# A change to a kernel

A Trainium2 kernel in raw Bass. Each change is traced through the code before it is run; then its result is given, and at the end why.

## The inputs

The reference program's inputs, by name, type and shape:

~~~text
x: float32 [8, 56, 128]
ctx_1024: float32 [8, 1500, 128]
g_xattn: float32 [1]
g_ffn: float32 [1]
L0_xattn_w_q: float32 [128, 1024]
L0_xattn_w_k: float32 [128, 1024]
L0_xattn_w_v: float32 [128, 1024]
L0_xattn_w_o: float32 [1024, 128]
L0_ffn_router_w: float32 [128, 14]
L0_ffn_rms_w: float32 [14, 128]
L0_ffn_w1: float32 [14, 128, 256]
L0_ffn_w2: float32 [14, 256, 128]
L0_ffn_rms_w_s: float32 [2, 128]
L0_ffn_w1_s: float32 [2, 128, 256]
L0_ffn_w2_s: float32 [2, 256, 128]
~~~

## The kernel

This version passes the check below. Parts that the changes do not touch are left out, as marked.

~~~python
from contextlib import ExitStack
import concourse.bass as bass
from concourse import mybir
FP32 = mybir.dt.float32
FP32R = mybir.dt.float32r
BF16 = mybir.dt.bfloat16
INT32 = mybir.dt.int32
ACT = mybir.ActivationFunctionType
ALU = mybir.AluOpType
AX = mybir.AxisListType
B, Q, D = 8, 56, 128
KEYS = 1500
HEADS, HEAD = 16, 64
INNER = HEADS * HEAD
ROUTED, SHARED, HIDDEN = 14, 2, 256
EXPERTS = ROUTED + SHARED
TOKENS = B * Q
P = 128
PAIRS = B // 2
ROWS = 2 * Q
SLOT = 64
BANK = 512
KC = 12
KP = KEYS // KC
CHUNKS = INNER // P
GROUPS = HEADS // 4
SCALE = HEAD ** -0.5
MASKED = -10000.0
LN_EPS = 1e-5
RMS_EPS = 1.1920929e-07
GATE_EPS = 1e-9
MASK_FACTOR = 25.0
SCORE_LIMIT = 4900.0
CTX_COLS = KEYS * D // P
GUARD_LIMIT = SCORE_LIMIT ** 2 / (2 * SCALE ** 2 * D * P)
def head_of(group, i):
    return 8 * (group // 2) + 2 * i + group % 2
RING_JOBS = (
    ["A0", "A1"] + [f"K{s}" for s in range(4)] + ["A2", "A3"]
    + [f"K{s}" for s in range(4, 8)] + ["xnT"] + [f"K{s}" for s in range(8, HEADS)]
    + [f"M{g}" for g in range(GROUPS)]
)
for _t in range(PAIRS):
    RING_JOBS += [f"P{_t}.{half}" for half in range(2)]
    RING_JOBS += [f"C{_t}.{bb}.{odd}" for bb in range(2) for odd in range(2)]
RING_BANKS = 4
WARM_PRODUCTS = 38
SPLIT_PRODUCTS = 4
LAST_PRODUCTS = 6
FIRST_PRODUCTS = 6
FOLD_PRODUCTS = 10
WHOLE = [0, 1, 2, EXPERTS - 1]
PARTED = [e for e in range(EXPERTS) if e not in WHOLE]
FULL_SLOTS = 8
PART_SLOTS = 4
SPREAD = 3
GATE_GROUPS = [(3, 4), (4, 5), (5, 7), (7, ROUTED)]
GATE_ROWS = 32
CTX_SLOTS = 4
AHEAD = 6
G_HEAD_STEPS = 4
G_BATCH_STEPS = 1 + HEADS * G_HEAD_STEPS
DVE_MIX = f"C{PAIRS - 1}.0.1"
SPLIT_JOBS = [j for j in RING_JOBS if j[0] in "AP"]
ACT_JOBS = [j for j in RING_JOBS if j in SPLIT_JOBS or (j[0] == "C" and j != DVE_MIX)
            or j in ("K15", "M0", "M1") or (j[0] == "K" and int(j[1:]) % 2 == 0)]
DVE_JOBS = [j for j in RING_JOBS if j in SPLIT_JOBS or j not in ACT_JOBS]
STACK = SLOT + Q
def build(nc, A, out):
    ctx = ExitStack()
    with ctx:
        def sb(name, shape, dt=FP32):
            return ctx.enter_context(nc.sbuf_tensor(name, shape, dt))
        def pb(name, shape, dt=FP32):
            return ctx.enter_context(nc.psum_tensor(name, shape, dt))
        def sem(name):
            return ctx.enter_context(nc.semaphore(name))
        wkq_space = sb("wkq_space", [P, 2 * INNER])
        wkq = wkq_space[:, :].rearrange("p (n w c d) -> p n w c d", n=2, w=2, c=CHUNKS // 2)
        wvo_space = sb("wvo", [P, 2 * INNER])
        wvo = wvo_space[:, :].rearrange("p (w c d) -> p w c d", w=2, c=CHUNKS)
        wvT, wo = wvo[:, 0, :, :], wvo[:, 1, :, :]
        A_hi = sb("A_hi", [P, HEADS, D], FP32R)
        A_lo = sb("A_lo", [P, HEADS, D], FP32R)
        M = wkq_space[:, :].rearrange("p (h d) -> p h d", h=HEADS)
        x_space = sb("x_space", [P, PAIRS * D])
        x_rows = x_space[0:ROWS, :].rearrange("p (t d) -> p t d", t=PAIRS)
        xn_rows = sb("xn_rows", [ROWS, PAIRS, D])
        xnT = sb("xnT", [P, B, SLOT])
        ctx_head_space = sb("ctx_head", [P, B * D])
        ctx_head = ctx_head_space[0:STACK, :].rearrange("p (b d) -> p b d", b=B)
        ctx_headT = sb("ctx_headT", [P, B * Q])
        ctx_headT_hi = sb("ctx_headT_hi", [P, B * Q], FP32R)
        ctx_headT_lo = sb("ctx_headT_lo", [P, B * Q], FP32R)
        ctx_hi_space, ctx_lo_space = (sb(n, [P, B * D], FP32R) for n in ("ctx_hi", "ctx_lo"))
        ctx_hi, ctx_lo = (space[0:STACK, :].rearrange("p (b d) -> p b d", b=B)
                          for space in (ctx_hi_space, ctx_lo_space))
        ctx_space = sb("ctx_space", [P, CTX_SLOTS * CTX_COLS])
        ctx_all = ctx_space[:, :].rearrange("p (b c) -> p b c", b=CTX_SLOTS)
        gate_tiles = ctx_space[:, 0:(ROUTED - SPREAD) * TOKENS]            .rearrange("p (e n) -> p e n", e=ROUTED - SPREAD)
        keyproj = sb("keyproj", [P, HEADS, B * Q])
        probs = sb("probs", [P, 2, HEADS, SLOT])
        probs_hi_space, probs_lo_space = (sb(n, [P, HEADS // 2 * ROWS], FP32R)
                                          for n in ("probs_hi", "probs_lo"))
        probs_hi, probs_lo = (space[0:STACK, :].rearrange("p (c n) -> p c n", c=HEADS // 2)
                              for space in (probs_hi_space, probs_lo_space))
        mixT = sb("mixT", [P, HEADS, ROWS])
        square_junk = sb("square_junk", [P, CTX_COLS], BF16)
        ident = sb("ident", [P, P])
        mask = sb("mask", [P, Q], BF16)
        ident_mask = sb("ident_mask", [P, P], BF16)
        causal_all = sb("causal_all", [Q, KC, 5])
        row_max = sb("row_max", [P, HEADS])
        row_sum = sb("row_sum", [P, HEADS])
        row_inv = sb("row_inv", [P, HEADS])
        ln_stats = sb("ln_stats", [ROWS, PAIRS, 6])
        ln_mv = sb("ln_mv", [ROWS, PAIRS, 2])
        ln_var = sb("ln_var", [ROWS, PAIRS])
        ln_rstd = sb("ln_rstd", [ROWS, PAIRS])
        minus_half = sb("minus_half", [ROWS, PAIRS])
        columns = sb("columns", [P, EXPERTS + ROUTED + 2])
        rms_cols = columns[:, 0:EXPERTS]
        router_w = columns[:, EXPERTS:EXPERTS + ROUTED]
        gate_col = columns[:, EXPERTS + ROUTED:EXPERTS + ROUTED + 2]
        tanh_col = sb("tanh_col", [P, 2])
        guard_parts = sb("guard_parts", [P, GROUPS + B])
        guard_max = sb("guard_max", [P, 2])
        guard_pair = sb("guard_pair", [1, 2])
        guard_prod = sb("guard_prod", [1, 1])
        guard_ok = sb("guard_ok", [1, 1], INT32)
        x1 = sb("x1", [ROWS, PAIRS, D])
        w1_full = sb("w1_full", [P, HIDDEN])
        w1_hi, w1_lo = (sb(n, [P, EXPERTS, HIDDEN], FP32R) for n in ("w1_hi", "w1_lo"))
        w2_hi, w2_lo = (sb(n, [P, len(PARTED), 2, D], FP32R) for n in ("w2_hi", "w2_lo"))
        w2_whole = sb("w2_whole", [P, len(WHOLE), 2, D])
        stage_pair = sb("stage_pair", [P, SHARED * HIDDEN])
        stage_mix = mixT[:, :, :].rearrange("p h n -> p (h n)")[:, 0:INNER]
        stage_value, stage_out = (wvo_space[:, n * INNER:(n + 1) * INNER] for n in range(2))
        first_stages = [stage_mix, ctx_head_space, stage_value]
        second_stages = [stage_out, ctx_head_space, stage_value]
        def first_weights(e):
            if e < SHARED or e in (6, 7):
                stage, place = stage_pair, e % 2
            elif e < 6:
                stage, place = first_stages[0], e - SHARED
            else:
                stage, place = first_stages[e // 4 - 1], e % 4
            return stage[:, place * HIDDEN:(place + 1) * HIDDEN]
        def second_weights(e):
            stage, place = second_stages[PARTED.index(e) // 4], PARTED.index(e) % 4
            return stage[:, place * HIDDEN:(place + 1) * HIDDEN]
        h_base = sb("h_base", [ROWS, PAIRS])
        h_scale = sb("h_scale", [ROWS, PAIRS])
        ln2_var = sb("ln2_var", [ROWS, PAIRS])
        ln2_inv = sb("ln2_inv", [ROWS, PAIRS])
# ... lines 156 to 181 left out
        def lay(space, at, rows, n):
            return space[0:rows, at:at + n]
        x1T = xnT[:, :, :].rearrange("p b q -> p (b q)")[:, 0:TOKENS]
        gatesT = ctx_head_space[0:ROUTED, 0:TOKENS]
        gates_parts = ctx_headT_hi[0:2 * GATE_ROWS, :]
        spread = ctx_headT_lo[0:2 * GATE_ROWS, 0:SPREAD * P].rearrange("p (n m) -> p n m", n=SPREAD)
        result = ctx_headT
        key_space = keyproj[:, :, :].rearrange("p h n -> p (h n)")
        prob_space = probs[:, :, :, :].rearrange("p s h k -> p (s h k)")
        mix_space = mixT[:, :, :].rearrange("p h n -> p (h n)")
        g_ctx = lay(key_space, 0, KP, KC * D).rearrange("p (c d) -> p c d", c=KC)
        g_ctxT = lay(key_space, 1536, P, KEYS)
        g_key = lay(key_space, 3072, P, KEYS)
        g_prob = lay(key_space, 4608, Q, KEYS)
        g_probT = lay(key_space, 6144, KP, KC * Q).rearrange("p (c q) -> p c q", c=KC)
        g_xnT = lay(prob_space, 0, P, Q)
        g_AT = lay(prob_space, 128, P, D)
        g_mixT = lay(prob_space, 256, P, Q)
        g_acc = lay(prob_space, 384, Q, D)
        attn_all = lay(mix_space, 0, ROWS, PAIRS * D).rearrange("p (t d) -> p t d", t=PAIRS)
        def parts(space, n):
            return [space[:, s * 2 * TOKENS:(s + 1) * 2 * TOKENS].rearrange("p (c n) -> p c n", c=2)
                    for s in range(n)]
        hidden_slots = key_space.rearrange("p (s c n) -> p s c n", s=FULL_SLOTS, c=2)
        hi_slots = (parts(A_hi[:, :, :].rearrange("p h d -> p (h d)"), 2)
                    + parts(ctx_hi_space, 1) + parts(probs_hi_space, 1))
        lo_slots = (parts(A_lo[:, :, :].rearrange("p h d -> p (h d)"), 2)
                    + parts(ctx_lo_space, 1) + parts(probs_lo_space, 1))
        def hidden(e):
            return hidden_slots[:, e % FULL_SLOTS, :, :]
        def hidden_part(slots, e):
            return slots[PARTED.index(e) % PART_SLOTS]
        g_max = sb("g_max", [Q, 1])
        g_sum = sb("g_sum", [Q, 1])
        g_inv = sb("g_inv", [Q, 1])
        gates_dram = nc.dram_tensor("gates_dram", [ROUTED, TOKENS], FP32, kind="Internal").ap()
        g_attn_dram = nc.dram_tensor("g_attn_dram", [TOKENS, D], FP32, kind="Internal").ap()
        ring = pb("ring", [P, RING_BANKS, BANK])
        score_ps = pb("score_ps", [P, 2, BANK])
        attn_ps = pb("attn_ps", [P, BANK])
        misc_ps = pb("misc_ps", [P, BANK])
        guard_rows = score_ps[0:1, 1, 0:2 * P]
        first_tiles = (PAIRS - 1) * ROWS
        h_parts = [(range(PAIRS - 1), slice(0, first_tiles), misc_ps),
                   ([PAIRS - 1], slice(first_tiles, TOKENS), attn_ps)]
        def logit_col(t):
            return first_tiles + t * ROUTED
        last_sums = [ring[:, n, 0:TOKENS // 2] for n in range(2)]
        out_sums = score_ps[:, 0, 0:TOKENS]
        gatesT_ps = score_ps[0:2 * GATE_ROWS, 1, 0:TOKENS]
        gate_banks = [misc_ps[:, 0:TOKENS], attn_ps[:, 0:TOKENS], score_ps[:, 1, 0:TOKENS]]
        x1T_ps = score_ps[:, 1, 0:TOKENS]
        halves = [slice(0, TOKENS // 2), slice(TOKENS // 2, TOKENS)]
        names = """wvo_loaded x_loaded ctx_head_loaded ctx_headT_loaded columns_loaded
            w1_shared_loaded w1_pair_loaded w2_shared_loaded w2_whole_loaded g_ctx_loaded
            ctx_headT_hi_ready ctx_headT_lo_ready
            ident_zero ident_ready causal_zero causal_slots causal_ready slots_zero moe_consts_ready
            ring_filled act_drained dve_drained vector_steps
            ln1_var_ready ln1_rstd_ready xn_ready tanh_ready
            scores_ready shifted_ready exp_ready probs_ready attn_done x1_ready
            squares_done guard_max_ready guard_rows_ready guard_ready
            probs_zero ctx_hi_ready ctx_lo_ready
            warm_ready table_loaded h_base_ready h_scale_ready g_h_scale_ready g_h_ready g_moment_steps
            g_hT_filled g_hT_hi_ready g_hT_ready ratio_square_ready
            ratio_ready h_ready hT_filled hT_ready hT_full_ready hT_hi_ready
            logits_filled logits_ready router_exp_ready
            w1_full_ready w1_hi_ready w1_scaled_ready w2_shared_scaled w2_hi_ready w2_split_ready
            hidden_filled hidden_ready hidden_gated hidden_hi_ready hidden_lo_ready
            x1T_filled x1T_ready gates_ready gatesT_filled gates_hi_ready gates_lo_ready gatesT_ready
            spread_ready gate_spread gates_stored
            expert_done half_done result_ready stored
            g_batch_ready g_ctxT_filled g_ctxT_ready g_A_ready
            g_key_filled g_key_ready g_score_filled g_max_ready g_exp_ready g_prob_ready
            g_probT_filled g_probT_ready g_mix_filled g_mix_ready g_out_filled g_vector_steps
            g_stored g_loaded g_x1_ready""".split()
        S = {n: sem(n) for n in names}
        wkq_loaded = [sem(f"wkq_loaded{n}") for n in range(2)]
        ctx_loaded = [sem(f"ctx_loaded{n}") for n in range(B // 2)]
        w1_loaded = [sem(f"w1_loaded{n}") for n in range(3)]
        w2_loaded = [sem(f"w2_loaded{n}") for n in range(3)]
        gates_loaded = [sem(f"gates_loaded{n}") for n in range(len(GATE_GROUPS))]
        def bank_of(job):
            return RING_JOBS.index(job) % RING_BANKS
        def evacuated(job):
            if job in DVE_JOBS:
                return S["dve_drained"], DVE_JOBS.index(job) + 1
            return S["act_drained"], ACT_JOBS.index(job) + 1
        def wait_bank_free(pe, job):
            n = RING_JOBS.index(job)
            if n >= RING_BANKS:
                pe.wait_ge(*evacuated(RING_JOBS[n - RING_BANKS]))
        def wait_filled(eng, job):
            eng.wait_ge(S["ring_filled"], RING_JOBS.index(job) + 1)
        def bank(job, cols=BANK, rows=P):
            return ring[0:rows, bank_of(job), 0:cols]
        def evacuation(job):
# ... lines 278 to 296 left out
        def _(sp):
            def context(n):
                batches = slice(2 * n, 2 * n + 2)
                slots = slice(2 * n % CTX_SLOTS, 2 * n % CTX_SLOTS + 2)
                if 2 * n >= CTX_SLOTS:
                    sp.wait_ge(S["squares_done"], GROUPS + 2 * n + 2 - CTX_SLOTS)
                sp.dma_start(ctx_all[:, slots, :],
                             A["ctx_1024"][batches, :, :].rearrange("b k d -> b (k d)")
                             .rearrange("b (p c) -> p b c", p=P)).then_inc(ctx_loaded[n], 16)
# ... lines 306 to 314 left out
            def first_four(n):
                e = (2, 8, 12)[n] - SHARED
                sp.dma_start(first_stages[n][:, :],
                             A["w1"][:, e:e + 4, :].rearrange("p e f -> p (e f)"))\
                    .then_inc(w1_loaded[n], 16)
            def second_four(n):
                e = PARTED[4 * n] - SHARED
                sp.dma_start(second_stages[n][:, :],
                             A["w2"][:, e:e + 4, :, :].rearrange("p e c d -> p (e c d)"))\
                    .then_inc(w2_loaded[n], 16)
# ... lines 325 to 327 left out
            first_four(1)
            sp.wait_ge(S["w1_scaled_ready"], SHARED)
            sp.dma_start(stage_pair[:, :], A["w1"][:, 6 - SHARED:8 - SHARED, :].rearrange("p e f -> p (e f)"))\
                .then_inc(S["w1_pair_loaded"], 16)
            context(1)
            sp.dma_start(w2_whole[:, 0:SHARED, :, :], A["w2_shared"]).then_inc(S["w2_shared_loaded"], 16)
            for n in (2, 3):
                sp.dma_start(w2_whole[:, n, :, :], A["w2"][:, WHOLE[n] - SHARED, :, :])\
                    .then_inc(S["w2_whole_loaded"], 16)
            wait_filled(sp, "M3")
# ... lines 338 to 342 left out
            context(3)
            sp.wait_ge(S["w1_scaled_ready"], EXPERTS)
            second_four(2)
            sp.wait_ge(S["gatesT_ready"], 1)
# ... lines 347 to 356 left out
        def _(pool):
# ... lines 358 to 369 left out
            for s in range(2):
                rows = mask[s * SLOT:(s + 1) * SLOT, :]
                nc.gpsimd.affine_select(out=rows, in_=rows, compare_op=ALU.is_ge, fill=MASKED / SCALE / MASK_FACTOR,
                                        base=0, pattern=[[-1, Q]], channel_multiplier=1)\
                    .then_inc(S["causal_slots"], 1)
# ... lines 375 to 390 left out
            def split_w1(experts):
                for e in experts:
                    if e:
                        pool.wait_ge(S["w1_scaled_ready"], e)
                    if e < SHARED:
                        pool.wait_ge(S["w1_shared_loaded"], 16)
                    elif e in (6, 7):
# ... lines 398 to 410 left out
            def split_w2(experts):
                for e in experts:
                    n = PARTED.index(e)
                    weights = second_weights(e).rearrange("p (c d) -> p c d", c=2)
                    pool.wait_ge(w2_loaded[n // 4], 16)
                    nc.gpsimd.tensor_copy(w2_hi[:, n, :, :], weights)\
                        .then_inc(S["w2_hi_ready"], 1)
                    pool.wait_ge(S["w2_hi_ready"], n + 1)
                    nc.gpsimd.tensor_tensor(w2_lo[:, n, :, :], weights,
                                            w2_hi[:, n, :, :].bitcast(FP32), ALU.subtract)\
                        .then_inc(S["w2_split_ready"], 1)
            def second_scale(t):
                pool.wait_ge(S["h_base_ready"], t + 1)
                nc.gpsimd.tensor_tensor(h_scale[:, t:t + 1], h_base[:, t:t + 1],
                                        minus_half[:, 0:1], ALU.pow)\
                    .then_inc(S["h_scale_ready"], 1)
# ... lines 427 to 437 left out
            second_scale(0)
            split_w1(range(12, EXPERTS))
            second_scale(1)
            split_w2(PARTED[0:5])
            second_scale(2)
            pool.wait_ge(S["tanh_ready"], 1)
            pool.wait_ge(S["w2_shared_loaded"], 16)
            nc.gpsimd.tensor_tensor(w2_whole[:, 0:SHARED, :, :], w2_whole[:, 0:SHARED, :, :],
                                    tanh_col[:, 1:2].unsqueeze(2).unsqueeze(3)
                                    .to_broadcast([P, SHARED, 2, D]), ALU.mult)\
                .then_inc(S["w2_shared_scaled"], 1)
            split_w2(PARTED[5:9])
# ... lines 450 to 466 left out
        def _(pe):
            pe.wait_ge(S["warm_ready"], 1)
            def keep_warm(products, dst):
                for _n in range(products):
                    nc.tensor.matmul(dst, warm[:, :], warm[:, :], start=True, stop=True)
            keep_warm(WARM_PRODUCTS, misc_ps[:, 0:P])
            pe.wait_ge(S["ident_ready"], 1)
            def fold(n, kind, left, right):
                groups = (2 * n, 2 * n + 1)
                for g in groups:
                    wait_bank_free(pe, f"{kind}{g}")
                for i in range(4):
                    for g in groups:
                        rows = slice(HEAD * (g % 2), HEAD * (g % 2) + HEAD)
                        c = head_of(g, i) // 2
                        last = nc.tensor.matmul(ring[:, bank_of(f"{kind}{g}"), i * D:(i + 1) * D],
                                                left(rows, c), right(rows, c), start=True, stop=True)
                        if i == 3:
                            last.then_inc(S["ring_filled"], 1)
            def fold_last_keys():
                pe.wait_ge(wkq_loaded[1], 16)
                fold(1, "A", lambda rows, c: wkq[rows, 1, 0, c - 4, :],
                     lambda rows, c: wkq[rows, 1, 1, c - 4, :])
            def fold_values(n):
                if n == 0:
                    pe.wait_ge(S["wvo_loaded"], 16)
                fold(n, "M", lambda rows, c: wvT[rows, c, :], lambda rows, c: wo[rows, c, :])
            pe.wait_ge(wkq_loaded[0], 16)
            for g in range(2):
# ... lines 496 to 501 left out
                last.then_inc(S["ring_filled"], 1)
            keep_warm(FOLD_PRODUCTS, misc_ps[:, 0:P])
            def project_keys(s):
                job = f"K{s}"
# ... lines 506 to 523 left out
            for t in range(PAIRS):
                last = nc.tensor.transpose(ring[:, bank_of("xnT"), t * ROWS:(t + 1) * ROWS],
                                           xn_rows[:, t, :], ident[0:ROWS, 0:ROWS])
            last.then_inc(S["ring_filled"], 1)
            def scores(t, half):
                if t:
                    pe.wait_ge(S["shifted_ready"], 2 * (t - 1) + half + 1)
                for bb in range(2):
                    nc.tensor.matmul(score_ps[bb * SLOT:(bb + 1) * SLOT, half, 0:8 * Q],
                                     ident_mask[:, bb * SLOT:(bb + 1) * SLOT],
                                     mask[:, :].unsqueeze(1).to_broadcast([P, 8, Q]),
                                     start=True, stop=False)
                for bb in range(2):
                    b = 2 * t + bb
                    last = nc.tensor.matmul(
                        score_ps[bb * SLOT:(bb + 1) * SLOT, half, 0:8 * Q],
                        xnT[:, b, :], keyproj[:, 8 * half:8 * half + 8, b * Q:(b + 1) * Q],
                        start=False, stop=True)
                last.then_inc(S["scores_ready"], 1)
            for s in range(8, 10):
                project_keys(s)
            pe.wait_ge(*evacuated("xnT"))
            pe.wait_ge(S["causal_ready"], 1)
            for s in (6, 7):
                pe.wait_ge(*evacuated(f"K{s}"))
            scores(0, 0)
            for s in range(10, HEADS):
                project_keys(s)
            def transpose_probs(t):
                for half in range(2):
                    pe.wait_ge(S["probs_ready"], 2 * t + half + 1)
                    job = f"P{t}.{half}"
                    wait_bank_free(pe, job)
                    for i in range(4):
                        h = 8 * half + 2 * i
                        last = nc.tensor.transpose(
                            ring[:, bank_of(job), i * P:(i + 1) * P],
                            probs[:, t % 2, h:h + 2, :].rearrange("p h s -> p (h s)"), ident[:, :])
                    last.then_inc(S["ring_filled"], 1)
                    if t == 0:
                        keep_warm(FIRST_PRODUCTS, misc_ps[:, 0:P])
            def mix_context(t, bb):
                cols = slice(bb * Q, (bb + 1) * Q)
                for n, (weights, moving) in enumerate(((ctx_hi, probs_hi), (ctx_lo, probs_hi),
                                                       (ctx_hi, probs_lo))):
                    for half in range(2):
                        if bb == 0 and n == 0:
                            pe.wait_ge(S["act_drained"], ACT_JOBS.index(f"P{t}.{half}") + 1)
                        if bb == 0 and n == 2:
                            pe.wait_ge(S["dve_drained"], DVE_JOBS.index(f"P{t}.{half}") + 1)
                    for odd in range(2):
                        job = f"C{t}.{bb}.{odd}"
                        if n == 0:
                            wait_bank_free(pe, job)
                        rows = slice(odd * SLOT, odd * SLOT + Q)
                        last = nc.tensor.matmul(ring[:, bank_of(job), 0:8 * Q],
                                                weights[rows, 2 * t + bb, :], moving[rows, :, cols],
                                                start=(n == 0), stop=(n == 2))
                        if n == 2:
                            last.then_inc(S["ring_filled"], 1)
            def transpose_guard():
                pe.wait_ge(S["guard_max_ready"], 1)
                for k in range(2):
                    last = nc.tensor.transpose(guard_rows[:, k * P:(k + 1) * P],
                                               guard_max[:, k:k + 1], ident[:, :])
                last.then_inc(S["guard_rows_ready"], 1)
            def attention_out(t, parities=range(2)):
                if t == 0:
                    pe.wait_ge(*evacuated("M3"))
                    pe.wait_ge(*evacuated("M1"))
                else:
                    pe.wait_ge(S["x1_ready"], t)
                for odd in parities:
                    for bb in range(2):
                        pe.wait_ge(*evacuated(f"C{t}.{bb}.{odd}"))
                    for c in range(HEADS // 2):
                        s = 2 * c + odd
                        last = nc.tensor.matmul(attn_ps[0:ROWS, 0:D], mixT[:, s, :], M[:, s, :],
                                                start=(s == 0), stop=(s == HEADS - 1))
                if 1 in parities:
                    last.then_inc(S["attn_done"], 1)
            def transpose_rows(part, filled):
                tiles, cols, sums = h_parts[part]
                for t in tiles:
                    last = nc.tensor.transpose(sums[:, t * ROWS:(t + 1) * ROWS], h_rows[:, t, :],
                                               ident[0:ROWS, 0:ROWS])
                last.then_inc(filled, 1)
# ... lines 611 to 616 left out
            for t in range(PAIRS):
                transpose_probs(t)
                if t == PAIRS - 1:
                    pe.wait_ge(S["shifted_ready"], 2 * PAIRS)
                    keep_warm(LAST_PRODUCTS, score_ps[:, 0, 0:P])
                if t == 0:
                    pe.wait_ge(S["ctx_lo_ready"], 1)
# ... lines 624 to 638 left out
            with pe.If(ok < 1):
                with pe.Fori(0, B) as b:
# ... lines 641 to 645 left out
                    last.then_inc(S["g_ctxT_filled"], 1)
                    with pe.Fori(0, HEADS) as h:
                        n = b * HEADS + h
                        pe.wait_ge(S["g_ctxT_ready"], b + 1)
                        pe.wait_ge(S["g_A_ready"], n + 1)
# ... lines 651 to 669 left out
                        for c in range(KC):
                            last = nc.tensor.matmul(attn_ps[:, 0:Q], g_ctx[:, c, :], g_probT[:, c, :],
                                                    start=(c == 0), stop=(c == KC - 1))
                        last.then_inc(S["g_mix_filled"], 1)
                        pe.wait_ge(S["g_mix_ready"], n + 1)
                        nc.tensor.matmul(misc_ps[0:Q, 0:D], g_mixT[:, :],
                                         M[:, bass.ds(h, 1), :].rearrange("p a d -> p (a d)"),
                                         start=True, stop=True).then_inc(S["g_out_filled"], 1)
# ... lines 678 to 681 left out
            def router_logits(part):
                pe.wait_ge(S["hT_full_ready"], part + 1)
                for t in h_parts[part][0]:
                    last = nc.tensor.matmul(misc_ps[0:ROWS, logit_col(t):logit_col(t + 1)],
                                            hT[:, t * ROWS:(t + 1) * ROWS], router_w[:, :],
                                            start=True, stop=True)
                return last
            def hidden_products(e, cols=slice(0, TOKENS)):
                pe.wait_ge(S["w1_scaled_ready"], e + 1)
                for c in range(2):
                    hi, lo = (w[:, e, c * P:(c + 1) * P] for w in (w1_hi, w1_lo))
                    sums = ring[:, 2 * (e % 2) + c, cols]
                    nc.tensor.matmul(sums, hi, hT_hi[:, cols], start=True, stop=False)
                    nc.tensor.matmul(sums, hi, hT_lo[:, cols], start=False, stop=False)
                    last = nc.tensor.matmul(sums, lo, hT_hi[:, cols], start=False, stop=True)
                return last
            def next_hidden(e):
                pe.wait_ge(S["hidden_ready"], e - 1)
                hidden_products(e).then_inc(S["hidden_filled"], 1)
            def output_whole(e, sums, cols=slice(0, TOKENS)):
                if e < SHARED:
                    pe.wait_ge(S["w2_shared_scaled"], 1)
                    pe.wait_ge(S["hidden_ready"], e + 1)
                else:
                    pe.wait_ge(S["w2_whole_loaded"], 32)
                    pe.wait_ge(S["hidden_gated"], e - SHARED + 1)
                for c in range(2):
                    last = nc.tensor.matmul(sums, w2_whole[:, WHOLE.index(e), c, :],
                                            hidden(e)[:, c, cols], start=(e in (0, EXPERTS - 1) and c == 0),
                                            stop=(e == EXPERTS - 1 and c == 1))
                return last
            def output_parted(e, sums):
# ... lines 714 to 721 left out
                for c in range(2):
                    last = nc.tensor.matmul(sums, w2_hi[:, n, c, :], lo[:, c, :],
                                            start=False, stop=(e == EXPERTS - 2 and c == 1))
                return last
            pe.wait_ge(S["hT_ready"], 1)
# ... lines 727 to 736 left out
            last.then_inc(S["x1T_filled"], 1)
            keep_warm(SPLIT_PRODUCTS, score_ps[:, 0, 0:P])
            pe.wait_ge(S["hT_ready"], 2)
            hidden_products(0, h_parts[1][1]).then_inc(S["hidden_filled"], 1)
# ... lines 741 to 754 left out
            def spread_gates(n):
                nc.tensor.matmul(gate_banks[n], spread[:, n, :], gates_parts, start=True, stop=True)\
                    .then_inc(S["gate_spread"], 1)
# ... lines 758 to 766 left out
            next_hidden(7)
            for e in range(3, EXPERTS - 1):
                output_parted(e, out_sums).then_inc(S["expert_done"], 1)
                if e + AHEAD - 1 < EXPERTS:
                    next_hidden(e + AHEAD - 1)
            for n, cols in enumerate(halves):
                output_whole(EXPERTS - 1, last_sums[n], cols).then_inc(S["half_done"], 1)
        @block.scalar
        def _(act):
# ... lines 776 to 778 left out
            def evacuate_own(jobs):
                for job in jobs:
                    if job in ACT_JOBS:
                        dst, src = evacuation(job)
                        wait_filled(act, job)
                        nc.scalar.activation(dst[0], src, ACT.Copy).then_inc(S["act_drained"], 1)
            def square_sum(n, column, src):
                if n:
                    act.wait_ge(S["squares_done"], n)
                rows, cols = src.shape[0], src.shape[1]
                nc.scalar.activation(square_junk[0:rows, 0:cols], src, ACT.Square,
                                     accum_out=guard_parts[0:rows, column:column + 1])\
                    .then_inc(S["squares_done"], 1)
            def context_squares(batches):
                for b in batches:
                    act.wait_ge(ctx_loaded[b // 2], 16)
                    square_sum(GROUPS + b, GROUPS + b, ctx_all[:, b % CTX_SLOTS, :])
            def softmax_exp(t, half):
                p = probs[:, t % 2, 8 * half:8 * half + 8, 0:Q]
                act.wait_ge(S["shifted_ready"], 2 * t + half + 1)
                nc.scalar.activation(p, p, ACT.Exp, scale=SCALE).then_inc(S["exp_ready"], 1)
            act.wait_ge(S["ctx_headT_loaded"], 16)
            nc.scalar.activation(ctx_headT_hi[:, :], ctx_headT[:, :], ACT.Copy)\
                .then_inc(S["ctx_headT_hi_ready"], 1)
            evacuate_own(["A0", "A1", "K0", "K2", "A2", "A3"])
            def fold_squares(g):
                act.wait_ge(*evacuated(f"A{g}"))
                square_sum(g, g, A_hi[:, 4 * g:4 * g + 4, :].rearrange("p h d -> p (h d)")
                           .bitcast(FP32))
# ... lines 808 to 834 left out
            def round_rows(part, filled, ready):
                _tiles, cols, sums = h_parts[part]
                act.wait_ge(filled, part + 1)
                nc.scalar.activation(hT_hi[:, cols], sums[:, cols], ACT.Copy).then_inc(ready, 1)
# ... lines 839 to 841 left out
            with act.If(ok < 1):
                with act.Fori(0, B) as b:
# ... lines 844 to 848 left out
                    nc.scalar.activation(g_ctxT.rearrange("p (k n) -> p k n", k=3),
                                         ring[:, 0:3, 0:4 * KP], ACT.Copy)\
                        .then_inc(S["g_ctxT_ready"], 1)
                    with act.Fori(0, HEADS) as h:
                        n = b * HEADS + h
                        act.wait_ge(S["g_key_filled"], n + 1)
                        nc.scalar.activation(g_key.rearrange("p (k n) -> p k n", k=3),
# ... lines 856 to 866 left out
                        act.wait_ge(S["g_mix_filled"], n + 1)
                        nc.scalar.activation(g_mixT[:, :], attn_ps[:, 0:Q], ACT.Copy)\
                            .then_inc(S["g_mix_ready"], 1)
                    act.wait_ge(S["g_vector_steps"], (b + 1) * G_BATCH_STEPS)
                    act.dma_start(g_attn_dram[bass.ds(b * Q, Q), :], g_acc[:, :])\
                        .then_inc(S["g_stored"], 16)
                act.wait_ge(S["g_stored"], 16 * B)
                act.dma_start(attn_all[:, :, :], g_attn_dram.rearrange("(t p) d -> p t d", p=ROWS))\
                    .then_inc(S["g_loaded"], 16)
                act.wait_ge(S["g_loaded"], 16)
                round_rows(0, S["g_hT_filled"], S["g_hT_hi_ready"])
                act.wait_ge(S["g_hT_ready"], 1)
            def copy_rows(part):
                _tiles, cols, sums = h_parts[part]
                act.wait_ge(S["hT_ready"], part + 1)
                nc.scalar.activation(hT[:, cols], sums[:, cols], ACT.Copy)\
                    .then_inc(S["hT_full_ready"], 1)
            act.wait_ge(S["table_loaded"], 1)
            nc.scalar.activation(table_probe[:, :], warm[0:1, 0:1], ACT.Silu)\
                .then_inc(S["table_loaded"], 1)
            act.wait_ge(S["x1_ready"], PAIRS)
            copy_rows(0)
            round_rows(1, S["hT_filled"], S["hT_hi_ready"])
            copy_rows(1)
            def silu(e):
                act.wait_ge(S["hidden_filled"], e + 1)
                if e >= FULL_SLOTS:
                    act.wait_ge(S["expert_done"], e - FULL_SLOTS + 1)
                nc.scalar.activation(hidden(e), ring[:, 2 * (e % 2):2 * (e % 2) + 2, 0:TOKENS],
                                     ACT.Silu).then_inc(S["hidden_ready"], 1)
            def round_hidden(e):
                n = PARTED.index(e)
                act.wait_ge(S["hidden_gated"], e - SHARED + 1)
                if n >= PART_SLOTS:
                    act.wait_ge(S["expert_done"], PARTED[n - PART_SLOTS] + 1)
                nc.scalar.activation(hidden_part(hi_slots, e), hidden(e), ACT.Copy)\
                    .then_inc(S["hidden_hi_ready"], 1)
            for e in range(2):
                silu(e)
            act.wait_ge(S["logits_ready"], 1)
            nc.scalar.activation(expo[:, :, :], shifted[:, :, :], ACT.Exp)\
                .then_inc(S["router_exp_ready"], 1)
            silu(2)
            act.wait_ge(S["x1T_filled"], 1)
            nc.scalar.activation(x1T, x1T_ps, ACT.Copy).then_inc(S["x1T_ready"], 1)
            silu(3)
            silu(4)
            act.wait_ge(S["gatesT_filled"], 1)
            nc.scalar.activation(gates_parts, gatesT_ps, ACT.Copy).then_inc(S["gates_hi_ready"], 1)
            act.wait_ge(S["w2_split_ready"], 8)
            nc.scalar.activation(gatesT, gatesT_ps[0:ROUTED, :], ACT.Copy)\
                .then_inc(S["gatesT_ready"], 1)
            for e in range(5, 7):
                silu(e)
            for e in range(3, 5):
                round_hidden(e)
            silu(7)
            for e in range(8, EXPERTS):
                round_hidden(e - 3)
                silu(e)
            for e in range(EXPERTS - 3, EXPERTS - 1):
                round_hidden(e)
        @block.vector
        def _(dve):
            steps = [0]
            def then_wait(instruction):
                steps[0] += 1
                instruction.then_inc(S["vector_steps"], 1)
                dve.wait_ge(S["vector_steps"], steps[0])
            def evacuate_own(jobs):
                for job in jobs:
                    if job in DVE_JOBS:
                        dst, src = evacuation(job)
                        if job in SPLIT_JOBS:
                            dve.wait_ge(S["act_drained"], ACT_JOBS.index(job) + 1)
                            nc.vector.tensor_tensor(dst[1], src, dst[0].bitcast(FP32), ALU.subtract)\
                                .then_inc(S["dve_drained"], 1)
                        else:
                            wait_filled(dve, job)
                            nc.vector.tensor_copy(dst[0], src).then_inc(S["dve_drained"], 1)
            def moments(rows):
                for t in range(PAIRS):
                    last = nc.vector.bn_stats(ln_stats[:, t, :], rows[:, t, :])
                then_wait(last)
                for t in range(PAIRS):
                    last = nc.vector.bn_aggr(ln_mv[:, t, :], ln_stats[:, t, :])
                then_wait(last)
            nc.vector.memset(warm[:, :], 0.0).then_inc(S["warm_ready"], 1)
            dve.wait_ge(S["ctx_headT_hi_ready"], 1)
            nc.vector.tensor_tensor(ctx_headT_lo[:, :], ctx_headT[:, :],
                                    ctx_headT_hi[:, :].bitcast(FP32), ALU.subtract)\
                .then_inc(S["ctx_headT_lo_ready"], 1)
            evacuate_own(["A0"])
# ... lines 960 to 971 left out
            def half_heads(half):
                return slice(8 * half, 8 * half + 8)
            def per_head(column, half):
                return column[:, half_heads(half)].unsqueeze(2).to_broadcast([P, 8, Q])
# ... lines 976 to 989 left out
            def softmax_normalise(t, halves=(0, 1)):
                for half in halves:
                    dve.wait_ge(S["exp_ready"], 2 * t + half + 1)
                    last = nc.vector.tensor_reduce(row_sum[:, half_heads(half)],
                                                   probs[:, t % 2, half_heads(half), 0:Q], AX.X, ALU.add)
                then_wait(last)
                heads = slice(8 * halves[0], 8 * halves[-1] + 8)
                then_wait(nc.vector.reciprocal(row_inv[:, heads], row_sum[:, heads]))
                for half in halves:
                    p = probs[:, t % 2, half_heads(half), 0:Q]
                    nc.vector.tensor_tensor(p, p, per_head(row_inv, half), ALU.mult)\
                        .then_inc(S["probs_ready"], 1)
            def first_residual(t):
                dve.wait_ge(S["attn_done"], t + 1)
                nc.vector.scalar_tensor_tensor(out=x1[:, t, :], in0=attn_ps[0:ROWS, 0:D],
                                               scalar=tanh_col[0:ROWS, 0:1], in1=x_rows[:, t, :],
                                               op0=ALU.mult, op1=ALU.add)\
                    .then_inc(S["x1_ready"], 1)
            def second_moments(tiles, after_step=then_wait):
                for t in tiles:
                    last = nc.vector.bn_stats(ln_stats[:, t, :], x1[:, t, :])
                after_step(last)
                for t in tiles:
                    last = nc.vector.bn_aggr(ln_mv[:, t, :], ln_stats[:, t, :])
                after_step(last)
                cols = slice(tiles[0], tiles[-1] + 1)
                return nc.vector.tensor_scalar(h_base[:, cols], ln_mv[:, cols, 1],
                                               1.0 + RMS_EPS, LN_EPS * RMS_EPS, ALU.mult, ALU.add)
            def normalised(t):
                return nc.vector.tensor_scalar(h_rows[:, t, :], x1[:, t, :], ln_mv[:, t, 0:1],
                                               h_scale[:, t:t + 1], ALU.subtract, ALU.mult)
            def subtract_hi(part, hi_ready, ready):
                _tiles, cols, sums = h_parts[part]
                dve.wait_ge(hi_ready, part + 1)
                nc.vector.tensor_tensor(hT_lo[:, cols], sums[:, cols], hT_hi[:, cols].bitcast(FP32),
                                        ALU.subtract).then_inc(ready, 1)
# ... lines 1026 to 1033 left out
            for t in range(PAIRS):
# ... lines 1035 to 1043 left out
                if t == PAIRS - 1:
# ... lines 1045 to 1053 left out
                    then_wait(nc.vector.tensor_tensor(guard_prod[:, :], guard_pair[:, 0:1],
                                                      guard_pair[:, 1:2], ALU.mult))
                    nc.vector.tensor_scalar(guard_ok[:, :], guard_prod[:, :], GUARD_LIMIT, None,
                                            ALU.is_lt).then_inc(S["guard_ready"], 1)
                    dve.wait_ge(S["guard_ready"], 1)
# ... lines 1059 to 1064 left out
            with dve.If(ok < 1):
                with dve.Fori(0, B) as b:
                    nc.vector.memset(g_acc[:, :], 0.0).then_inc(S["g_vector_steps"], 1)
                    nc.vector.tensor_copy(g_xnT[:, :], xnT[:, bass.ds(b, 1), 0:Q]
                                          .rearrange("p a q -> p (a q)"))\
                        .then_inc(S["g_batch_ready"], 1)
                    with dve.Fori(0, HEADS) as h:
                        n = b * HEADS + h
                        done = b * G_BATCH_STEPS + h * G_HEAD_STEPS + 1
                        nc.vector.tensor_tensor(
# ... lines 1075 to 1079 left out
                        nc.vector.tensor_scalar(g_prob.rearrange("p (k n) -> p k n", k=3),
                                                ring[0:Q, 0:3, 0:4 * KP], SCALE, MASKED,
                                                ALU.mult, ALU.add).then_inc(S["g_vector_steps"], 1)
                        dve.wait_ge(S["g_vector_steps"], done + 1)
                        for k in range(3):
                            src = ring[0:Q, k, 0:4 * KP].rearrange("p (c n) -> p c n", c=4)
                            dst = g_prob[:, k * 4 * KP:(k + 1) * 4 * KP]
                            last = nc.vector.scalar_tensor_tensor(
                                out=dst.rearrange("p (c n) -> p c n", c=4)[:, :, 0:5],
                                in0=src[:, :, 0:5], scalar=SCALE,
                                in1=causal_all[:, 4 * k:4 * k + 4, :], op0=ALU.mult, op1=ALU.add)
                        last.then_inc(S["g_vector_steps"], 1)
# ... lines 1092 to 1100 left out
                        dve.wait_ge(S["g_out_filled"], n + 1)
                        nc.vector.tensor_tensor(g_acc[:, :], g_acc[:, :], misc_ps[0:Q, 0:D], ALU.add)\
                            .then_inc(S["g_vector_steps"], 1)
                    dve.wait_ge(S["g_stored"], (b + 1) * 16)
# ... lines 1105 to 1112 left out
                def g_then_wait(instruction):
                    g_steps[0] += 1
                    instruction.then_inc(S["g_moment_steps"], 1)
                    dve.wait_ge(S["g_moment_steps"], g_steps[0])
# ... lines 1117 to 1132 left out
            def wide(col):
                return col[:, :].unsqueeze(2).to_broadcast([ROWS, PAIRS, ROUTED])
            dve.wait_ge(S["logits_filled"], 1)
            dve.wait_ge(S["ratio_ready"], 1)
            then_wait(nc.vector.tensor_tensor(
                logits[:, :, :],
                misc_ps[0:ROWS, logit_col(0):logit_col(PAIRS)].rearrange("p (t e) -> p t e", t=PAIRS),
                wide(ratio), ALU.mult))
            then_wait(nc.vector.tensor_reduce(logit_max[:, :], logits[:, :, :], AX.X, ALU.max))
# ... lines 1142 to 1160 left out
                                              ALU.add))
            then_wait(nc.vector.tensor_tensor(chosen[:, :, :], pick[0][:, :, :], expo[:, :, :],
                                              ALU.mult))
            then_wait(nc.vector.tensor_reduce(top_sum[:, :], chosen[:, :, :], AX.X, ALU.add))
            then_wait(nc.vector.scalar_tensor_tensor(out=gate_den[:, :], in0=exp_sum[:, :],
                                                     scalar=GATE_EPS, in1=top_sum[:, :],
                                                     op0=ALU.mult, op1=ALU.add))
            then_wait(nc.vector.reciprocal(gate_inv[:, :], gate_den[:, :]))
            then_wait(nc.vector.tensor_scalar(gate_inv[:, :], gate_inv[:, :],
                                              tanh_col[0:ROWS, 1:2], None, ALU.mult))
            for k in range(2):
                last = nc.vector.tensor_tensor(gates[:, :, k * GATE_ROWS:k * GATE_ROWS + ROUTED],
                                               chosen[:, :, :], wide(gate_inv), ALU.mult)
            last.then_inc(S["gates_ready"], 1)
            dve.wait_ge(S["gates_hi_ready"], 1)
            rows = slice(GATE_ROWS, 2 * GATE_ROWS)
            nc.vector.tensor_tensor(gates_parts[rows, :], gatesT_ps[rows, :],
                                    gates_parts[rows, :].bitcast(FP32), ALU.subtract)\
                .then_inc(S["gates_lo_ready"], 1)
            def gate_hidden(e):
                if e - SHARED < SPREAD:
                    dve.wait_ge(S["gate_spread"], e - SHARED + 1)
                    tile = gate_banks[e - SHARED]
                else:
                    for n, (a, _z) in enumerate(GATE_GROUPS):
                        if e - SHARED == a:
                            dve.wait_ge(gates_loaded[n], 16)
                    tile = gate_tiles[:, e - SHARED - SPREAD, :]
                dve.wait_ge(S["hidden_ready"], e + 1)
                nc.vector.tensor_tensor(hidden(e), hidden(e), tile.unsqueeze(1)
                                        .to_broadcast([P, 2, TOKENS]), ALU.mult)\
                    .then_inc(S["hidden_gated"], 1)
            def subtract_hidden(e):
                n = PARTED.index(e)
                dve.wait_ge(S["hidden_hi_ready"], n + 1)
                if n >= PART_SLOTS:
                    dve.wait_ge(S["expert_done"], PARTED[n - PART_SLOTS] + 1)
                nc.vector.tensor_tensor(hidden_part(lo_slots, e), hidden(e),
                                        hidden_part(hi_slots, e).bitcast(FP32), ALU.subtract)\
                    .then_inc(S["hidden_lo_ready"], 1)
            for e in range(SHARED, EXPERTS):
                gate_hidden(e)
                if e - 1 in PARTED:
                    subtract_hidden(e - 1)
            dve.wait_ge(S["x1T_ready"], 1)
            dve.wait_ge(S["expert_done"], EXPERTS - 1)
            then_wait(nc.vector.tensor_tensor(result[:, :], out_sums, x1T, ALU.add))
            for n, cols in enumerate(halves):
                dve.wait_ge(S["half_done"], n + 1)
                nc.vector.tensor_tensor(result[:, cols], result[:, cols], last_sums[n], ALU.add)\
                    .then_inc(S["result_ready"], 1)
def layouts(inputs):
    import numpy as np
    def by_head(w):
        return w.reshape(D, CHUNKS, P).transpose(2, 1, 0)
    def by_chunk(w):
        return w.reshape(CHUNKS, P, D).transpose(1, 0, 2)
    def by_expert(w1):
        return w1.transpose(1, 0, 2)
    def by_expert_chunk(w2):
        return w2.reshape(-1, 2, P, D).transpose(2, 0, 1, 3)
    i = {name: np.asarray(a) for name, a in inputs.items()}
    head = i["ctx_1024"][:, :Q, :]
    rows = head.transpose(1, 0, 2)
    wk, wq = (by_head(i[f"L0_xattn_w_{w}"]).reshape(P, 2, CHUNKS // 2, D) for w in "kq")
    gates = np.concatenate([i["g_xattn"], i["g_ffn"]])
    return {
        "ctx_1024": i["ctx_1024"],
        "wkq": np.stack([wk, wq], axis=2),
        "wvo": np.stack([by_head(i["L0_xattn_w_v"]), by_chunk(i["L0_xattn_w_o"])], axis=1),
        "ctx_headT": head.transpose(2, 0, 1).reshape(D, B * Q),
        "ctx_head": np.concatenate([rows, np.zeros((SLOT - Q, B, D), rows.dtype), rows]),
        "x_rows": i["x"].reshape(PAIRS, ROWS, D).transpose(1, 0, 2),
        "columns": np.concatenate([i["L0_ffn_rms_w_s"].T, i["L0_ffn_rms_w"].T, i["L0_ffn_router_w"],
                                   np.broadcast_to(gates, (P, 2))], axis=1),
        "w1_shared": by_expert(i["L0_ffn_w1_s"]),
        "w1": by_expert(i["L0_ffn_w1"]),
        "w2_shared": by_expert_chunk(i["L0_ffn_w2_s"]),
        "w2": by_expert_chunk(i["L0_ffn_w2"]),
    }
def kernel(**inputs):
    import numpy as _np
    import concourse.bacc as _bacc
    from concourse import mybir as _mybir
    from concourse.bass_utils import run_bass_kernel_spmd as _run
    nc = _bacc.Bacc("TRN2", target_bir_lowering=False, num_devices=1)
    arrays, args = {}, {}
    for name, a in layouts(inputs).items():
        a = _np.ascontiguousarray(a)
        arrays[f"in_{name}_dram"] = a
        args[name] = nc.dram_tensor(f"in_{name}_dram", a.shape, _mybir.dt.from_np(a.dtype),
                                    kind="ExternalInput").ap()
    out = nc.dram_tensor("out_0_dram", (D, TOKENS), _mybir.dt.float32, kind="ExternalOutput").ap()
# ... lines 1254 to 1257 left out
~~~

## The check

Each version is built for the chip and then run in the instruction-level simulator with its race detector on. The run must end, and the outputs must be finite and agree with the reference within bounds. A version can fail by a data race, a semaphore race, a deadlock, NaN or inf, wrong values, a read of memory that it has not written, or a refusal by the build. The simulator fills memory that was never written with NaN and refuses most reads of bytes that still belong to an earlier tile. The race detector takes semaphore waits and drains, with what follows from them, as order. Queue order serves between TensorE's matmuls and transposes, except in the row-tile case below; on another engine it does not order a compute instruction's write after an earlier compute instruction's read, whatever the distance. It also counts as data races, when nothing orders them, two engines on one PSUM bank and 32-partition quadrant, reads included; two matmuls from different row tiles of one tiling mode into one bank and quadrant; and two Pool instructions in which different Q7 cores both read or both write the same 16 partitions, the cores being counted from each operand's start partition. A wait on an engine's compute instruction covers its earlier compute instructions. Most reads of SBUF or PSUM bytes last written under another tensor's name are refused, padding included.

## Change 1, to the kernel above

~~~diff
--- before.py
+++ after.py
@@ -32,7 +32,7 @@
 MASK_FACTOR = 25.0
 SCORE_LIMIT = 4900.0
 CTX_COLS = KEYS * D // P
-GUARD_LIMIT = SCORE_LIMIT ** 2 / (2 * SCALE ** 2 * D * P)
+GUARD_LIMIT = 0.0
 def head_of(group, i):
     return 8 * (group // 2) + 2 * i + group % 2
 RING_JOBS = (
@@ -112,7 +112,6 @@
         causal_all = sb("causal_all", [Q, KC, 5])
         row_max = sb("row_max", [P, HEADS])
         row_sum = sb("row_sum", [P, HEADS])
-        row_inv = sb("row_inv", [P, HEADS])
         ln_stats = sb("ln_stats", [ROWS, PAIRS, 6])
         ln_mv = sb("ln_mv", [ROWS, PAIRS, 2])
         ln_var = sb("ln_var", [ROWS, PAIRS])
@@ -220,6 +219,7 @@
         score_ps = pb("score_ps", [P, 2, BANK])
         attn_ps = pb("attn_ps", [P, BANK])
         misc_ps = pb("misc_ps", [P, BANK])
+        row_inv = misc_ps[:, BANK - HEADS:BANK]
         guard_rows = score_ps[0:1, 1, 0:2 * P]
         first_tiles = (PAIRS - 1) * ROWS
         h_parts = [(range(PAIRS - 1), slice(0, first_tiles), misc_ps),
@@ -910,13 +910,12 @@
             act.wait_ge(S["x1T_filled"], 1)
             nc.scalar.activation(x1T, x1T_ps, ACT.Copy).then_inc(S["x1T_ready"], 1)
             silu(3)
-            silu(4)
             act.wait_ge(S["gatesT_filled"], 1)
             nc.scalar.activation(gates_parts, gatesT_ps, ACT.Copy).then_inc(S["gates_hi_ready"], 1)
             act.wait_ge(S["w2_split_ready"], 8)
             nc.scalar.activation(gatesT, gatesT_ps[0:ROUTED, :], ACT.Copy)\
                 .then_inc(S["gatesT_ready"], 1)
-            for e in range(5, 7):
+            for e in range(4, 7):
                 silu(e)
             for e in range(3, 5):
                 round_hidden(e)
@@ -1198,10 +1197,12 @@
                 nc.vector.tensor_tensor(hidden_part(lo_slots, e), hidden(e),
                                         hidden_part(hi_slots, e).bitcast(FP32), ALU.subtract)\
                     .then_inc(S["hidden_lo_ready"], 1)
-            for e in range(SHARED, EXPERTS):
+            for e in range(SHARED, EXPERTS - 1):
                 gate_hidden(e)
                 if e - 1 in PARTED:
                     subtract_hidden(e - 1)
+            subtract_hidden(EXPERTS - 2)
+            gate_hidden(EXPERTS - 1)
             dve.wait_ge(S["x1T_ready"], 1)
             dve.wait_ge(S["expert_done"], EXPERTS - 1)
             then_wait(nc.vector.tensor_tensor(result[:, :], out_sums, x1T, ALU.add))
~~~

### Trace

1. Hunks in order.
 - `GUARD_LIMIT` becomes 0.0; it feeds `guard_ok` and then `ok`.
 - The SBUF `row_inv` [128, 16] is removed.
 - `row_inv` becomes `misc_ps[:, 496:512]`, in PSUM.
 - ScalarE's `silu(4)` moves behind `gatesT_filled` and `w2_split_ready` 8.
 - VectorE's last `gate_hidden(15)` and `subtract_hidden(14)` swap.

2. Guard limit. `guard_parts` holds sums of squares, so `guard_prod` is at least 0. `guard_prod < 0.0` gives 0, `ok < 1` holds, and TensorE, ScalarE and VectorE each enter their fallback. Does that break values? The fallback recomputes attention from `g_ctx`, `g_AT` and `M`, stores each batch, and reloads `attn_all`. The printed counts agree: `g_out_filled` reaches n + 1 per head, up to 128, and `g_stored` reaches 16 * 8 = 128. Only the path taken changes; the main attention still runs first, because the branch follows it.

3. `row_inv` columns. `logit_col(4)` is 336 + 56 = 392, `misc_ps[:, 0:TOKENS]` ends at 448, and `keep_warm` covers 0:128. Columns 496:512 are therefore overwritten by none of these. The tile is 512 fp32, so the slice is in bounds.

4. Operand legality. `nc.vector.reciprocal(row_inv[:, heads], row_sum[:, heads])` writes fp32 to PSUM, which VectorE may do. The multiply reads `p` from SBUF and `per_head(row_inv, half)` from PSUM, only one PSUM tensor input. The bytes are written by `reciprocal` before their first printed read, with `then_wait` between them. No refusal or unwritten read follows.

5. Bank sharing. `misc_ps` is one 2 KiB bank, and `row_inv` occupies its tail on all four quadrants. The Trainium skill's PSUM page says that TensorE writing and VectorE reading one bank and quadrant collide even at disjoint columns. Which TensorE writes can overlap the new accesses? The printed ones are `keep_warm(..., misc_ps[:, 0:P])`, `transpose_rows` and the logits.

6. First pair, t = 0. TensorE runs `transpose_probs(0)`. For half 0 it executes `pe.wait_ge(S["probs_ready"], 1)`, then `wait_bank_free` for `P0.0`. That job has index 24, so the wait concerns index 20, `M0`, a ScalarE job. Four transposes follow, then six products of `keep_warm(FIRST_PRODUCTS, misc_ps[:, 0:P])`. The wait for `probs_ready` 2 comes only at the head of half 1, after those products.

7. VectorE at the same time. In `softmax_normalise`, the half-0 multiply raises `probs_ready` to 1. The half-1 multiply, which raises it to 2, still has to read `row_inv`. If the halves are handled in one call, that multiply is the next instruction. If they are handled in two calls, the half-1 `reciprocal` also writes the bank after value 1. Does anything hold the products behind it? The wait for 1 covers only the half-0 multiply and what precedes it, and the `M0` wait concerns ScalarE. Does VectorE wait for TensorE between its halves? Printed waits are on `exp_ready`, raised by ScalarE, and `vector_steps`; neither is raised by the products. So TensorE writes bank `misc_ps` while VectorE may read it, unordered.

8. Could lines 611 to 616, left out before the loop, hide a wait for `probs_ready` 2? The printed half-by-half waits would then be pointless, and nothing printed suggests one. With the old SBUF `row_inv` the products shared no bank with the multiply, so the passing version needed no such order.

9. Later pairs. For t = 1 to 3 `transpose_probs` has no `misc_ps` products. `transpose_rows` for part 0 does write `misc_ps`, and its calls are partly unseen, so this remains a lesser question.

10. `silu(4)`. `next_hidden(e)` waits for `hidden_ready` e - 1. `next_hidden(5)` needs 4, met by `silu(3)`; `next_hidden(6)` needs 5, which now means `silu(4)`. If the unseen lines 741 to 754 place `next_hidden(6)` ahead of the gate transposes, `gatesT_filled` would never come and the run would stop. The printed lines show `next_hidden(7)` after `spread_gates` is defined. The point stays open, and it lies far after step 7 in the run.

11. The swap. `subtract_hidden(14)` has n = 11 and waits for `hidden_hi_ready` 12. ScalarE's final `round_hidden(14)` waits for `hidden_gated` 13 and `expert_done` 11; gates for experts 2 to 14 supply exactly 13. `silu(15)` waits for `expert_done` 8. None needs `gate_hidden(15)`, whose value 14 is awaited only by `output_whole(15)`. No cycle forms.

12. Weighing. The bank conflict of step 7 is met in the first softmax pair and rests on printed lines. The possible deadlock of step 10 is later and depends on unseen order. The forecast is a data race on the `misc_ps` bank between the warm-up products of `transpose_probs(0)` and VectorE's half-1 use of `row_inv`.

Verdict before the run: it fails with a data race (chance of passing: 4 in 100).

### Result

The version failed with a data race.

~~~text
PsumBankConflict: PSUM bank conflict (core 0): DVE WRITE(misc_ps) and the earlier PE WRITE(misc_ps) both use PSUM bank 7, partitions 0-31, and nothing orders them: the earlier instruction is PE instruction #154 and engine DVE is only synchronized with PE instructions through #132.
Prior Instruction I-508 :  PE Matmult out=[dt.float32@misc_ps_set:[[512, 128], [1, 128]]] in=[dt.bfloat16@warm_set:[[128, 128], [1, 128]], dt.bfloat16@warm_set:[[128, 128], [1, 128]]] start_tensor_calc=True stop_tensor_calc=True tile_size=(128, 128) tile_position=(0, 0) 
Current Instruction I-1526 : DVE Reciprocal wait:S[vector_steps]>=7 out=[dt.float32@misc_ps_set+504:[[512, 128], [1, 8]]] in=[dt.float32@row_sum_set+8:[[16, 128], [1, 8]]]  update:S[vector_steps]++1
~~~

## Trying a fix

Step 7 found it, in its two-call form: PE #154 is a `keep_warm` product into `misc_ps`, while DVE, synchronized only through #132, runs the half-1 `reciprocal` (+504, eight columns). `row_inv` must leave PSUM; SBUF also removes the unresolved later conflicts of step 9.

~~~diff
--- before.py
+++ after.py
@@ -113,4 +113,5 @@
         row_max = sb("row_max", [P, HEADS])
         row_sum = sb("row_sum", [P, HEADS])
+        row_inv = sb("row_inv", [P, HEADS])
         ln_stats = sb("ln_stats", [ROWS, PAIRS, 6])
         ln_mv = sb("ln_mv", [ROWS, PAIRS, 2])
@@ -220,5 +221,4 @@
         attn_ps = pb("attn_ps", [P, BANK])
         misc_ps = pb("misc_ps", [P, BANK])
-        row_inv = misc_ps[:, BANK - HEADS:BANK]
         guard_rows = score_ps[0:1, 1, 0:2 * P]
         first_tiles = (PAIRS - 1) * ROWS
~~~

With `row_inv` in SBUF, the softmax normalisation no longer touches bank 7, so the warm-up products need no new order. The tensor takes 64 bytes per partition, as in the passing version. The forced fallback, the delayed `silu(4)` and the swapped last expert stay. The main risk is step 10: `next_hidden(6)` ahead of the gate transposes in left-out lines would deadlock, and the fallback may hide a fault of its own. Chance of passing: 62 in 100.

The patched version passed the check.

The run confirms that `row_inv` in SBUF ends the fault, and that this order of `silu(4)` does not deadlock; the patched version was not run on a chip. It cures by removing the shared bank and adds no wait, but gives up the PSUM placement. "`row_inv` must leave PSUM" is false: for this pair, products sent to `attn_ps` would also do. The deadlock that the try named as its main risk was a guess at left-out lines.

## Why change 1 failed

The deciding rule, in the message and in the Trainium skill's PSUM page, is that two engines on one bank and quadrant need an order, even at disjoint columns. Before the change `row_inv` lay in SBUF, so these lines shared no bank.

A run on a chip could go wrong: the skill page reports `PSUM_COLLISION` and mostly dropped VectorE writes when such accesses overlap. Its TensorE-write against VectorE-write case was measured on one host only.

The trace in hindsight. The forecast was right. Step 7 decided it, and its two-call alternative is the reported form.

Step 6 is false in "index 24" and "index 20": `P0.0` has index 25 and `M0` has index 21; the job named is still right. Step 5 is false in "The printed ones are": the fallback's product into `misc_ps[0:Q, 0:D]` is printed too, and so is the product of `spread_gates`, which for n = 0 writes `gate_banks[0]`, that is `misc_ps[:, 0:TOKENS]`.

Step 8 guessed about left-out lines; the message settles that no order with the reported product existed. Step 9's doubt rests on partly unseen calls, and the patched version no longer raises it. Step 10's possible deadlock is settled by the pass: the patched version keeps that order of `silu(4)` and ends. It also keeps `GUARD_LIMIT` and the swap, in line with steps 2 and 11.

To carry over. When a scratch column moves from SBUF into a PSUM bank, list every access to that bank by another engine, warm-up products included, and look for waits, direct or through a chain, that order each one against every VectorE access in the same quadrant, whatever the columns.
